# A change to a kernel

A Trainium2 kernel in raw Bass. Each change is traced through the code before it is run; then its result is given, and at the end why.

## The inputs

From the reference program:

~~~python
kernel_name = 'mk_dlrm_tower_d1_rec_r8_5c25bf'
~~~

The reference program's inputs, by name, type and shape:

~~~text
dense_ctx: float32 [1024, 16]
ids: int32 [1024, 39]
tbl_0: float32 [12500, 16]
tbl_1: float32 [1250, 16]
tbl_2: float32 [1000, 16]
tbl_3: float32 [12500, 16]
tbl_4: float32 [12500, 16]
tbl_5: float32 [12500, 16]
tbl_6: float32 [125000, 16]
tbl_7: float32 [125000, 16]
tbl_8: float32 [125000, 16]
tbl_9: float32 [125000, 16]
tbl_10: float32 [1250, 16]
tbl_11: float32 [125000, 16]
tbl_12: float32 [1000, 16]
tbl_13: float32 [1000, 16]
tbl_14: float32 [125000, 16]
tbl_15: float32 [1000, 16]
tbl_16: float32 [1250, 16]
tbl_17: float32 [125000, 16]
tbl_18: float32 [12500, 16]
tbl_19: float32 [12500, 16]
tbl_20: float32 [1000, 16]
tbl_21: float32 [1000, 16]
tbl_22: float32 [125000, 16]
tbl_23: float32 [1250, 16]
tbl_24: float32 [1000, 16]
tbl_25: float32 [1250, 16]
tbl_26: float32 [1250, 16]
tbl_27: float32 [125000, 16]
tbl_28: float32 [12500, 16]
tbl_29: float32 [1250, 16]
tbl_30: float32 [125000, 16]
tbl_31: float32 [1000, 16]
tbl_32: float32 [12500, 16]
tbl_33: float32 [1000, 16]
tbl_34: float32 [1000, 16]
tbl_35: float32 [12500, 16]
tbl_36: float32 [125000, 16]
tbl_37: float32 [1250, 16]
tbl_38: float32 [1250, 16]
W_top1: float32 [400, 512]
b_top1: float32 [512]
W_top2: float32 [512, 256]
b_top2: float32 [256]
W_top3: float32 [256, 1]
L0_rec_f0: float32 [1521, 128]
L0_rec_f1: float32 [4992, 128]
L0_rec_f2: float32 [4992, 128]
~~~

## The kernel

This version passes the check below.

~~~python
from contextlib import ExitStack
import numpy as np
import concourse.bass as bass
from concourse import mybir
F32 = mybir.dt.float32
F32R = mybir.dt.float32r
U32 = mybir.dt.uint32
ALU = mybir.AluOpType
ACT = mybir.ActivationFunctionType
AX_X = mybir.AxisListType.X
P = 128
B, F, D, G = 1024, 39, 16, 128
H1, H2 = 512, 256
DENSE = 16
TB = P // D
TILES = 4
GCOLS = TILES * P
BATCH = P
GROUPS = BATCH * D // GCOLS
STEPS = GROUPS * TILES
NBATCH = B // BATCH
NGROUP = GROUPS * NBATCH
SHIFTS = F // 2 + 1
SPT = P // F
KT = -(-SHIFTS // SPT)
KR = SPT * F
FX = F + 1
SHIFTED = 16 * (SHIFTS + SPT)
FB = 4
BANKS = -(-F // FB)
RING = 5
ACT_BANKS = (0, 3, 5, 8)
NA = len(ACT_BANKS)
DVE_BANKS = tuple(q for q in range(BANKS) if q not in ACT_BANKS)
MACS = sum(min(FB, F - FB * q) for q in DVE_BANKS)
CHAINS = 2
TERMS = NA * FB
W1_CHUNKS = 3
S3_BANK, X1_BANK, MISC_BANK = 5, 6, 7
SPLIT = (0, 1, 2, 3)
NS = len(SPLIT)
CIN1_ORDER = (0, 1, 4, 5, 6, 2, 3)
PRODUCTS = ((0, 1), (0, 4), (0, 7), (1, 1), (1, 4), (1, 7), (2, 1))
SCALARS = (1, 0)
S3_AT = 5
HIGHS = ((0, 6), (0, 9), (1, 2), (1, 5))
POOL_LOWS = {0: (0, 1), 1: (2, 3)}
CIN1 = ((1, 6), (1, 9), (2, 2), (2, 5), (2, 8), (3, 1), (3, 3))
STORE_X1, SPLIT_X1 = (3, 4), (3, 5)
CIN3 = (7, 8, 9)
L1_BANKS = ((6, 0, 1, 2), (3, 4, 0, 1))
L2_BANKS = ((6, 2), (3, 4))
L3_BANKS = (5, 2)
ROWS_AT = (9, 3)
TURNS = ((9, 7), (10, 0), (10, 4), (10, 8))
TREE = (8, 4, 2)
def layout_constants():
    mask = (np.arange(P)[:, None] // D == np.arange(TB)[None, :]).astype(np.float32)
    return mask, np.eye(P, dtype=np.float32)
def rows_of(k):
    return min(SPT, SHIFTS - SPT * k) * F
def pair_rows():
    s = np.arange(SHIFTS)[:, None]
    f = np.arange(F)[None, :]
    g = (f + s) % F
    return (f * F + g).reshape(-1), (g * F + f)[1:].reshape(-1)
def cin_tower(nc, dense_ctx, ids, tables, w_top1, b_top1, w_top2, b_top2, w_top3,
              w0_pair, w0_mirror, f1, f2, c_mask, c_eye, out):
    with ExitStack() as ctx:
        def sb(name, shape, dt=F32):
            return ctx.enter_context(nc.sbuf_tensor(name, shape, dt))
        def sem(name):
            return ctx.enter_context(nc.semaphore(name))
        w1_high = sb("w1_high", [P, F * G], F32R)
        w1_low = sb("w1_low", [P, F * G], F32R)
        w2 = sb("w2", [P, F, G])
        w0 = sb("w0", [KR, KT, G])
        w0_high = sb("w0_high", [KR, NS, G], F32R)
        w0_low = sb("w0_low", [KR, NS, G], F32R)
        mask = sb("mask", [P, TB])
        eye = sb("eye", [P, P])
        ids_now = sb("ids_now", [P, F], U32)
        x0_in = sb("x0_in", [P, F, D])
        x0_rows = sb("x0_rows", [P, 2, F * D])
        x0_cols = sb("x0_cols", [2 * F, BATCH * D])
        x0_copy = sb("x0_copy", [KR, GCOLS])
        prods = sb("prods", [P, KT, GCOLS])
        prods_high = sb("prods_high", [KR, NS, GCOLS], F32R)
        prods_low = sb("prods_low", [KR, NS, GCOLS], F32R)
        x1_high = sb("x1_high", [P, 2, GCOLS], F32R)
        x1_low = sb("x1_low", [P, 2, GCOLS], F32R)
        x0_scal = sb("x0_scal", [P, 2, TILES, FX])
        x0_diag = sb("x0_diag", [P, 2, TB, FX])
        terms = sb("terms", [P, 2, TERMS, G])
        x2 = sb("x2", [P, 2, G])
        s3 = sb("s3", [P, FX, BATCH])
        r1 = sb("r1", [P, B])
        r2 = sb("r2", [P, B])
        r3 = sb("r3", [P, B])
        wt1 = sb("wt1", [P, 3, H1])
        wt1_dense = sb("wt1_dense", [DENSE, H1])
        wt2 = sb("wt2", [P, H1 // P, H2])
        wt3 = sb("wt3", [P, H2 // P])
        bt1 = sb("bt1", [P, H1 // P])
        bt2 = sb("bt2", [P, H2 // P])
        dense_rows = sb("dense_rows", [P, NBATCH, DENSE])
        dense_t = sb("dense_t", [DENSE, B])
        w1_raw = s3[:, :, :].rearrange("p f b -> p (f b)")[:, 0:F * G]
        terms_flat = terms[:, :, :, :].rearrange("p a t g -> p (a t g)")
        w0_a, w0_b = (terms_flat[0:KR, i * KT * G:(i + 1) * KT * G] for i in range(2))
        h1 = terms_flat[:, 0:2 * H1 // P * 512].rearrange("p (h c n) -> p h c n", h=2, c=H1 // P)
        h2 = prods[:, 0:2 * H2 // P, :].rearrange("p (h c) n -> p h c n", h=2)
        y_row = x0_cols[0:1, 0:B]
        ps = ctx.enter_context(nc.psum_tensor("ps", [P, 8, 512], F32))
        s_ids = sem("ids_loaded")
        s_const = sem("constants_loaded")
        s_w1 = [sem(f"w1_loaded{c}") for c in range(W1_CHUNKS)]
        s_w0 = sem("w0_loaded")
        s_w2 = sem("w2_loaded")
        s_top = sem("mlp_weights_loaded")
        s_gather = sem("rows_gathered")
        s_ones = sem("ones_set")
        s_w1h = sem("w1_high_ready")
        s_w1l = sem("w1_low_ready")
        s_w0s = sem("w0_folded")
        s_w0h = sem("w0_high_ready")
        s_w0l = sem("w0_low_ready")
        s_rows = sem("rows_put_aside")
        s_turn = sem("x0_transposed")
        s_cols = sem("x0_cols_stored")
        s_shift = sem("shifted_rows_loaded")
        s_prod = sem("products_ready")
        s_high = sem("product_highs_ready")
        s_low1 = sem("product_lows_ready")
        s_x1 = sem("x1_summed")
        s_x1h = sem("x1_high_ready")
        s_x1l = sem("x1_low_ready")
        s_r1 = sem("r1_ready")
        s_st = sem("scalars_turned")
        s_scal = sem("scalars_stored")
        s_y = sem("y_bank_ready")
        s_ya = sem("y_bank_scaled")
        s_mac = sem("macs_done")
        s_tree = sem("partial_adds")
        s_x2 = sem("x2_ready")
        s_diag = sem("x0_diag_ready")
        s_s3 = sem("s3_summed")
        s_s3e = sem("s3_stored")
        s_l3 = sem("r3_summed")
        s_r = sem("r2_r3_stored")
        s_den = sem("dense_turned")
        s_dene = sem("dense_stored")
        s_h1 = sem("h1_summed")
        s_h1e = sem("h1_stored")
        s_h2 = sem("h2_summed")
        s_h2e = sem("h2_stored")
        s_out = sem("y_summed")
        s_oute = sem("y_stored")
        s_done = sem("output_written")
        CREDIT_A, CREDIT_MAC, CREDIT_X2, CREDIT_S3, CREDIT_S3E, CREDIT_R = NA, MACS, 2, 2, 1, 1
        def banks_before(kind, n):
            t, q = divmod(n, BANKS)
            return t * len(kind) + sum(1 for k in kind if k < q)
        def macs_before(n):
            t, q = divmod(n, BANKS)
            return t * MACS + sum(min(FB, F - FB * k) for k in DVE_BANKS if k < q)
        def prologue_then_batches(eng, step, prologue, tail):
            prologue()
            for u in range(2):
                step(0, u, False)
            with eng.Fori(0, NBATCH - 1) as bt:
                for u in range(2, STEPS + 2):
                    step(bt, u, False)
            for u in range(2, STEPS):
                step(NBATCH - 1, u, True)
            tail(NBATCH - 1)
        block = ctx.enter_context(nc.Block())
        @block.sync
        def _(sp):
            sp.dma_start(ids_now[:, :], ids[0:BATCH, :].bitcast(U32)).then_inc(s_ids, 16)
            sp.dma_start(w0_a.rearrange("r (k m) -> r k m", m=G), w0_pair.rearrange("k r m -> r k m")).then_inc(s_w0, 16)
            sp.dma_start(w0_b.rearrange("r (k m) -> r k m", m=G), w0_mirror.rearrange("k r m -> r k m")).then_inc(s_w0, 16)
            f1_v = f1.rearrange("(f g) m -> g f m", g=G)
            n = F // W1_CHUNKS
            for c in range(W1_CHUNKS):
                sp.dma_start(w1_raw[:, c * n * G:(c + 1) * n * G].rearrange("p (f m) -> p f m", m=G),
                             f1_v[:, c * n:(c + 1) * n, :]).then_inc(s_w1[c], 16)
            sp.dma_start(w2[:, :, :], f2.rearrange("(f g) m -> g f m", g=G)).then_inc(s_w2, 16)
            def load_ids(bt):
                sp.wait_ge(s_gather, bt * (16 * F))
                sp.dma_start(ids_now[:, :], ids[bass.ds(bt * BATCH, BATCH), :].bitcast(U32)) \
                    .then_inc(s_ids, 16)
            def shift(gf, j):
                if j > 0:
                    sp.wait_ge(s_x1, gf)
                at = j % GROUPS * GCOLS
                for i in range(SPT):
                    sp.dma_start(x0_copy[i * F:(i + 1) * F, :], x0_cols[0:F, at:at + GCOLS]) \
                        .then_inc(s_shift, 16)
                for n in range(SHIFTS):
                    k, i = divmod(n, SPT)
                    sp.dma_start(prods[i * F:(i + 1) * F, k, :], x0_cols[n:n + F, at:at + GCOLS]) \
                        .then_inc(s_shift, 16)
            load_ids(1)
            sp.wait_ge(s_cols, 1)
            shift(0, 0)
            with sp.Fori(0, NBATCH - 2) as bt:
                for j in range(1, GROUPS):
                    shift(bt * GROUPS + j, j)
                load_ids(bt + 2)
                shift(bt * GROUPS + GROUPS, GROUPS)
            for gf in range((NBATCH - 2) * GROUPS + 1, NGROUP):
                shift(gf, gf % GROUPS or GROUPS)
            for h in range(2):
                sp.wait_ge(s_oute, h + 1)
                sp.dma_start(out.rearrange("b o -> o b")[:, h * 512:(h + 1) * 512],
                             y_row[:, h * 512:(h + 1) * 512]).then_inc(s_done, 16)
            sp.wait_ge(s_done, 32)
        @block.gpsimd
        def _(pool):
            pool.sem_inc(s_x2, CREDIT_X2)
            def gather(f):
                pool.indirect_dma_start(
                    out=x0_in[:, f, :], out_offset=None, in_=tables[f],
                    in_offset=bass.IndirectOffsetOnAxis(ap=ids_now[:, f:f + 1], axis=0),
                ).then_inc(s_gather, 16)
            def split_low(gf, i):
                pool.wait_ge(s_high, gf * NS + i + 1)
                nc.gpsimd.tensor_tensor(prods_low[:, i, :], prods[0:KR, SPLIT[i], :],
                                        prods_high[:, i, :].bitcast(F32), ALU.subtract).then_inc(s_low1, 1)
            def prologue():
                pool.wait_ge(s_ids, 16)
                for f in range(F):
                    gather(f)
                for i in range(NS):
                    split_low(0, i)
            def add_up(bt, u, front=True):
                gf = bt * GROUPS + u // TILES + 1
                if front:
                    for i in POOL_LOWS.get(u % TILES, ()):
                        split_low(gf, i)
                t = terms[:, u % 2]
                pool.wait_ge(s_ya, bt * (STEPS * NA) + NA * (u + 1) + CREDIT_A)
                pool.wait_ge(s_mac, bt * (STEPS * MACS) + MACS * (u + 1) + CREDIT_MAC)
                for i, n in enumerate(TREE):
                    if i:
                        pool.wait_ge(s_tree, bt * (STEPS * len(TREE)) + len(TREE) * u + i)
                    nc.gpsimd.tensor_tensor(t[:, 0:n], t[:, 0:n], t[:, n:2 * n], ALU.add).then_inc(s_tree, 1)
                pool.wait_ge(s_tree, bt * (STEPS * len(TREE)) + len(TREE) * (u + 1))
                pool.wait_ge(s_s3, bt * STEPS + u - 1 + CREDIT_S3)
                nc.gpsimd.tensor_tensor(x2[:, u % 2], t[:, 0], t[:, 1], ALU.add).then_inc(s_x2, 1)
            def share(done, n, steps):
                left = F - done
                return range(done + left * n // steps, done + left * (n + 1) // steps)
            prologue()
            pool.wait_ge(s_ids, 2 * 16)
            pool.wait_ge(s_rows, 1)
            wanted, ahead = ROWS_AT[0], 12
            for f in range(ahead):
                gather(f)
            for u in range(wanted):
                if u < wanted - 1:
                    for f in share(ahead, u, wanted - 1):
                        gather(f)
                add_up(0, u)
            with pool.Fori(0, NBATCH - 2) as bt:
                pool.wait_ge(s_ids, (bt + 3) * 16)
                pool.wait_ge(s_rows, bt + 2)
                add_up(bt, wanted)
                for n in range(STEPS - 1):
                    for f in share(0, n, STEPS - 1):
                        gather(f)
                    add_up(bt, wanted + 1 + n)
            for u in range(wanted, 2 * STEPS):
                add_up(NBATCH - 2, u, u < 2 * STEPS - TILES)
        @block.tensor
        def _(pe):
            pe.sem_inc(s_s3, CREDIT_S3)
            def may_turn(bt, r):
                if r == 0:
                    pe.wait_ge(s_rows, bt + 2)
                    pe.wait_ge(s_scal, bt * GROUPS + GROUPS)
                else:
                    pe.wait_ge(s_cols, (bt + 1) * 4 + r)
            def turn(r, bank):
                rows = x0_rows[:, :, :].rearrange("p t (f d) -> p (t f) d", d=D)
                for i in range(4):
                    mm = nc.tensor.transpose(ps[0:2 * F, bank, i * P:(i + 1) * P],
                                             rows[:, :, 4 * r + i], eye[:, :])
                mm.then_inc(s_turn, 1)
            def turn_scalars(gf, j):
                pe.wait_ge(s_const, 16 * 2)
                pe.wait_ge(s_scal, gf)
                if j == GROUPS:
                    pe.wait_ge(s_cols, gf + 4)
                for t in range(TILES):
                    at = (j % GROUPS * TILES + t) * P
                    mm = nc.tensor.transpose(ps[:, MISC_BANK, t * F:(t + 1) * F],
                                             x0_cols[0:F, at:at + P], eye[0:F, 0:F])
                mm.then_inc(s_st, 1)
            def cin1(gf, k, first=False, cols=None):
                if k == CIN1_ORDER[0] and not first:
                    pe.wait_ge(s_r1, gf)
                rows = rows_of(k)
                if k in SPLIT:
                    i = SPLIT.index(k)
                    pe.wait_ge(s_low1, gf * NS + i + 1)
                    passes = ((w0_high[:, i, :], prods_high[:, i, :]), (w0_low[:, i, :], prods_high[:, i, :]),
                              (w0_high[:, i, :], prods_low[:, i, :]))
                else:
                    pe.wait_ge(s_prod, gf * KT + k + 1)
                    passes = ((w0[0:rows, k, :], prods[0:rows, k, :]),)
                if cols is not None:
                    pe.wait_ge(s_cols, cols)
                for n, (w, x) in enumerate(passes):
                    mm = nc.tensor.matmul(ps[:, X1_BANK, :], w, x, start=(k == CIN1_ORDER[0] and n == 0),
                                          stop=(k == CIN1_ORDER[-1] and n == len(passes) - 1))
                if k == CIN1_ORDER[-1]:
                    mm.then_inc(s_x1, 1)
            def cin2(bt, u, q, turn_next):
                n = BANKS * u + q
                old = n - RING
                if old % BANKS in ACT_BANKS:
                    pe.wait_ge(s_ya, bt * (STEPS * NA) + banks_before(ACT_BANKS, old + 1) + CREDIT_A)
                else:
                    pe.wait_ge(s_mac, bt * (STEPS * MACS) + macs_before(old + 1) + CREDIT_MAC)
                if u % TILES == 0 and q == 0:
                    pe.wait_ge(s_x1h, bt * GROUPS + u // TILES + 1)
                    pe.wait_ge(s_x1l, bt * GROUPS + u // TILES + 1)
                par, at = u // TILES % 2, u % TILES * P
                width = min(FB, F - FB * q) * G
                y = ps[:, n % RING, 0:width]
                high = w1_high[:, q * FB * G:q * FB * G + width]
                low = w1_low[:, q * FB * G:q * FB * G + width]
                nc.tensor.matmul(y, x1_high[:, par, at:at + P], high, start=True, stop=False)
                nc.tensor.matmul(y, x1_high[:, par, at:at + P], low, start=False, stop=False)
                if turn_next:
                    may_turn(bt, TURNS.index((u, q)))
                nc.tensor.matmul(y, x1_low[:, par, at:at + P], high, start=False, stop=True) \
                    .then_inc(s_y, 1)
            def sum_s3(bt, u):
                pe.wait_ge(s_x2, bt * STEPS + u - 1 + CREDIT_X2)
                pe.wait_ge(s_diag, bt * STEPS + u - 1)
                pe.wait_ge(s_s3e, bt * STEPS + u - 2 + CREDIT_S3E)
                nc.tensor.matmul(ps[:, S3_BANK, 0:TB * FX], x2[:, u % 2, :],
                                 x0_diag[:, u % 2].rearrange("p b f -> p (b f)"),
                                 start=True, stop=True).then_inc(s_s3, 1)
            def cin3(bt, lo, hi, scalars=NGROUP):
                if lo == 0:
                    pe.wait_ge(s_s3e, bt * STEPS + STEPS + CREDIT_S3E)
                    pe.wait_ge(s_scal, scalars)
                for f in range(lo, hi):
                    mm = nc.tensor.matmul(ps[:, MISC_BANK, 0:BATCH], w2[:, f, :], s3[:, f, :],
                                          start=(f == 0), stop=(f == F - 1))
                if hi == F:
                    mm.then_inc(s_l3, 1)
            def prologue():
                pe.wait_ge(s_const, 16 * 2)
                pe.wait_ge(s_top, 16 * 7)
                for c in range(NBATCH // 4):
                    for i in range(4):
                        mm = nc.tensor.transpose(ps[0:DENSE, c, i * P:(i + 1) * P],
                                                 dense_rows[:, 4 * c + i, :], eye[:, :])
                    mm.then_inc(s_den, 1)
                pe.wait_ge(s_dene, NBATCH // 4)
                pe.wait_ge(s_rows, 1)
                for r in range(4):
                    turn(r, r)
                pe.wait_ge(s_cols, 1)
                turn_scalars(0, 0)
                pe.wait_ge(s_w0s, 1)
                pe.wait_ge(s_w0h, NS)
                pe.wait_ge(s_w0l, NS)
                for k in CIN1_ORDER:
                    cin1(0, k, True)
                pe.wait_ge(s_w1h, W1_CHUNKS)
                pe.wait_ge(s_w1l, W1_CHUNKS)
                pe.wait_ge(s_cols, 4)
                pe.wait_ge(s_w2, 16)
            def step(bt, u, last):
                tile, j = u % TILES, u // TILES + 1
                front = not (last and j == GROUPS)
                gf = bt * GROUPS + j
                for q in range(BANKS):
                    turns = not last and (u, q) in TURNS
                    if (tile, q) == SCALARS and j == 2:
                        pe.wait_ge(s_r, bt * 2 + CREDIT_R)
                    cin2(bt, u, q, turns)
                    if q == S3_AT and u >= 2:
                        sum_s3(bt, u)
                    if turns:
                        turn(TURNS.index((u, q)), MISC_BANK)
                    if front and (tile, q) == SCALARS:
                        turn_scalars(gf, j)
                    if front and (tile, q) in CIN1:
                        n = CIN1.index((tile, q))
                        cin1(gf, CIN1_ORDER[n], False, bt * 4 + 8 if n == KT - 1 and j == GROUPS - 1 and not last else None)
                    if u == STEPS + 1 and q in CIN3:
                        part = CIN3.index(q)
                        cin3(bt, F * part // len(CIN3), F * (part + 1) // len(CIN3), gf + 1)
            def layer1(h):
                cols = slice(h * 512, (h + 1) * 512)
                terms1 = [(wt1_dense, dense_t)] + [(wt1[:, k, :], x) for k, x in enumerate((r1, r2, r3))]
                for c, bank in enumerate(L1_BANKS[h]):
                    if h == 0 and bank < RING:
                        pe.wait_ge(s_ya, NBATCH * STEPS * NA + CREDIT_A)
                        pe.wait_ge(s_mac, NBATCH * STEPS * MACS + CREDIT_MAC)
                    for k, (w, x) in enumerate(terms1):
                        mm = nc.tensor.matmul(ps[:, bank, :], w[:, c * P:(c + 1) * P], x[:, cols],
                                              start=(k == 0), stop=(k == len(terms1) - 1))
                    mm.then_inc(s_h1, 1)
            def layer2(h):
                for c, bank in enumerate(L2_BANKS[h]):
                    for k in range(H1 // P):
                        if c == 0:
                            pe.wait_ge(s_h1e, 4 * h + k + 1)
                        mm = nc.tensor.matmul(ps[:, bank, :], wt2[:, k, c * P:(c + 1) * P],
                                              h1[:, h, k, :], start=(k == 0), stop=(k == H1 // P - 1))
                    mm.then_inc(s_h2, 1)
            def layer3(h):
                for k in range(H2 // P):
                    pe.wait_ge(s_h2e, 2 * h + k + 1)
                    mm = nc.tensor.matmul(ps[0:1, L3_BANKS[h], :], wt3[:, k:k + 1], h2[:, h, k, :],
                                          start=(k == 0), stop=(k == H2 // P - 1))
                mm.then_inc(s_out, 1)
            def tail(bt):
                sum_s3(bt, STEPS)
                pe.wait_ge(s_r1, NGROUP)
                layer1(0)
                sum_s3(bt, STEPS + 1)
                layer2(0)
                cin3(bt, 0, F)
                layer3(0)
                pe.wait_ge(s_r, 2 * NBATCH + CREDIT_R)
                layer1(1)
                layer2(1)
                layer3(1)
            prologue_then_batches(pe, step, prologue, tail)
        @block.scalar
        def _(act):
            act.dma_start(eye[:, :], c_eye[:, :]).then_inc(s_const, 16)
            act.dma_start(mask[:, :], c_mask[:, :]).then_inc(s_const, 16)
            act.dma_start(wt1[:, :, :], w_top1[0:3 * P, :].rearrange("(k p) n -> p k n", p=P)) \
                .then_inc(s_top, 16)
            act.dma_start(wt1_dense[:, :], w_top1[3 * P:3 * P + DENSE, :]).then_inc(s_top, 16)
            act.dma_start(wt2[:, :, :], w_top2.rearrange("(k p) n -> p k n", p=P)).then_inc(s_top, 16)
            act.dma_start(wt3[:, :], w_top3[:, :]).then_inc(s_top, 16)
            act.dma_start(bt1[:, :], b_top1[:, :]).then_inc(s_top, 16)
            act.dma_start(bt2[:, :], b_top2[:, :]).then_inc(s_top, 16)
            act.dma_start(dense_rows[:, :, :], dense_ctx.rearrange("(c p) k -> p c k", p=P)) \
                .then_inc(s_top, 16)
            act.sem_inc(s_ya, CREDIT_A)
            act.sem_inc(s_s3e, CREDIT_S3E)
            act.sem_inc(s_r, CREDIT_R)
            def put_aside(bt):
                act.wait_ge(s_gather, (bt + 1) * (16 * F))
                nc.scalar.activation(
                    x0_rows[:, :, :],
                    x0_in[:, :, :].rearrange("p f d -> p (f d)").unsqueeze(1).to_broadcast([P, 2, F * D]),
                    ACT.Copy).then_inc(s_rows, 1)
            def store_cols(bt, r):
                if r == 0:
                    act.wait_ge(s_shift, bt * (GROUPS * SHIFTED))
                act.wait_ge(s_turn, bt * 4 + r + 1)
                nc.scalar.activation(
                    x0_cols[:, :].rearrange("k (b d) -> k d b", d=D)[:, 4 * r:4 * r + 4, :],
                    ps[0:2 * F, MISC_BANK, :].rearrange("k (d b) -> k d b", d=4), ACT.Copy).then_inc(s_cols, 1)
            def store_first_cols(samples, n):
                act.wait_ge(s_turn, 4)
                nc.scalar.activation(
                    x0_cols[:, :].rearrange("k (b d) -> k d b", d=D)[:, :, samples],
                    ps[0:2 * F, 0:4, :].rearrange("k r (d b) -> k (r d) b", d=4)[:, :, samples],
                    ACT.Copy).then_inc(s_cols, n)
            def store_scalars(gf, j, guard):
                act.wait_ge(s_st, gf + 1)
                if guard:
                    act.wait_ge(s_diag, (gf - 1) * TILES)
                nc.scalar.activation(x0_scal[:, j % 2, :, 0:F],
                                     ps[:, MISC_BANK, 0:TILES * F].rearrange("p (t f) -> p t f", f=F),
                                     ACT.Copy).then_inc(s_scal, 1)
            def split_high(gf, i):
                act.wait_ge(s_prod, gf * KT + SPLIT[i] + 1)
                nc.scalar.activation(prods_high[:, i, :], prods[0:KR, SPLIT[i], :], ACT.Copy).then_inc(s_high, 1)
            def store_x1(gf, j):
                act.wait_ge(s_x1, gf + 1)
                nc.scalar.activation(x1_high[:, j % 2, :], ps[:, X1_BANK, :], ACT.Copy).then_inc(s_x1h, 1)
            def scale(bt, u, q):
                if q == ACT_BANKS[0]:
                    act.wait_ge(s_x2, bt * STEPS + u - 1 + CREDIT_X2)
                    if u % TILES == 0:
                        act.wait_ge(s_scal, bt * GROUPS + u // TILES + 1)
                act.wait_ge(s_y, bt * (STEPS * BANKS) + BANKS * u + q + 1)
                for i in range(FB):
                    f = FB * q + i
                    op = nc.scalar.activation(
                        terms[:, u % 2, FB * ACT_BANKS.index(q) + i, :],
                        ps[:, (BANKS * u + q) % RING, i * G:(i + 1) * G], ACT.Copy,
                        scale=x0_scal[:, u // TILES % 2, u % TILES, f:f + 1])
                op.then_inc(s_ya, 1)
            def store_s3(bt, u):
                if u == 2:
                    act.wait_ge(s_r, bt * 2 + CREDIT_R)
                act.wait_ge(s_s3, bt * STEPS + u - 1 + CREDIT_S3)
                at = (u - 2) * TB
                nc.scalar.activation(s3[:, :, at:at + TB],
                                     ps[:, S3_BANK, 0:TB * FX].rearrange("p (b f) -> p f b", f=FX),
                                     ACT.Copy).then_inc(s_s3e, 1)
            def store_r(bt):
                act.wait_ge(s_s3e, bt * STEPS + STEPS + CREDIT_S3E)
                nc.scalar.activation(r2[:, bass.ds(bt * BATCH, BATCH)], s3[:, F, :], ACT.Copy).then_inc(s_r, 1)
                act.wait_ge(s_l3, bt + 1)
                nc.scalar.activation(r3[:, bass.ds(bt * BATCH, BATCH)], ps[:, MISC_BANK, 0:BATCH],
                                     ACT.Copy).then_inc(s_r, 1)
            def prologue():
                act.wait_ge(s_w0s, 1)
                for i, k in enumerate(SPLIT):
                    nc.scalar.activation(w0_high[:, i, :], w0[:, k, :], ACT.Copy).then_inc(s_w0h, 1)
                n = F // W1_CHUNKS * G
                for c in range(W1_CHUNKS):
                    act.wait_ge(s_w1[c], 16)
                    nc.scalar.activation(w1_high[:, c * n:(c + 1) * n], w1_raw[:, c * n:(c + 1) * n],
                                         ACT.Copy).then_inc(s_w1h, 1)
                for c in range(NBATCH // 4):
                    act.wait_ge(s_den, c + 1)
                    nc.scalar.activation(dense_t[:, c * 512:(c + 1) * 512], ps[0:DENSE, c, :],
                                         ACT.Copy).then_inc(s_dene, 1)
                put_aside(0)
                store_first_cols(slice(0, GCOLS // D), 1)
                act.wait_ge(s_ones, 1)
                store_scalars(0, 0, False)
                store_first_cols(slice(GCOLS // D, BATCH), 3)
                for i in range(NS):
                    split_high(0, i)
                store_x1(0, 0)
            def step(bt, u, last):
                tile, j = u % TILES, u // TILES + 1
                front = not (last and j == GROUPS)
                gf = bt * GROUPS + j
                for q in range(BANKS):
                    if q in ACT_BANKS:
                        scale(bt, u, q)
                    if q == S3_AT + 1 and u >= 2:
                        store_s3(bt, u)
                    if not last and (u, q) == ROWS_AT:
                        put_aside(bt + 1)
                    if not last and (u, q) in TURNS:
                        store_cols(bt + 1, TURNS.index((u, q)))
                    if front and (tile, q) == SCALARS:
                        store_scalars(gf, j, True)
                    if front and (tile, q) in HIGHS:
                        split_high(gf, HIGHS.index((tile, q)))
                    if front and (tile, q) == STORE_X1:
                        store_x1(gf, j)
                if u == STEPS + 1:
                    store_r(bt)
            def store_h1(h):
                for c, bank in enumerate(L1_BANKS[h]):
                    act.wait_ge(s_h1, 4 * h + c + 1)
                    nc.scalar.activation(h1[:, h, c, :], ps[:, bank, :], ACT.Relu,
                                         bias=bt1[:, c:c + 1]).then_inc(s_h1e, 1)
            def store_h2(h):
                for c, bank in enumerate(L2_BANKS[h]):
                    act.wait_ge(s_h2, 2 * h + c + 1)
                    nc.scalar.activation(h2[:, h, c, :], ps[:, bank, :], ACT.Relu,
                                         bias=bt2[:, c:c + 1]).then_inc(s_h2e, 1)
            def store_y(h):
                act.wait_ge(s_out, h + 1)
                nc.scalar.activation(y_row[:, h * 512:(h + 1) * 512], ps[0:1, L3_BANKS[h], :],
                                     ACT.Copy).then_inc(s_oute, 1)
            def tail(bt):
                store_s3(bt, STEPS)
                store_h1(0)
                store_s3(bt, STEPS + 1)
                store_h2(0)
                store_r(bt)
                store_y(0)
                store_h1(1)
                store_h2(1)
                store_y(1)
            prologue_then_batches(act, step, prologue, tail)
        @block.vector
        def _(dve):
            dve.sem_inc(s_mac, CREDIT_MAC)
            def multiply(gf, k):
                if k == 0:
                    dve.wait_ge(s_shift, gf * SHIFTED + SHIFTED)
                rows = rows_of(k)
                nc.vector.tensor_tensor(prods[0:rows, k, :], prods[0:rows, k, :], x0_copy[0:rows, :],
                                        ALU.mult).then_inc(s_prod, 1)
            def split_x1(gf, j):
                dve.wait_ge(s_x1h, gf + 1)
                nc.vector.tensor_tensor(x1_low[:, j % 2, :], ps[:, X1_BANK, :],
                                        x1_high[:, j % 2, :].bitcast(F32), ALU.subtract).then_inc(s_x1l, 1)
                nc.vector.tensor_reduce(r1[:, bass.ds(gf * (GCOLS // D), GCOLS // D)],
                                        ps[:, X1_BANK, :].rearrange("p (b d) -> p b d", d=D),
                                        AX_X, ALU.add).then_inc(s_r1, 1)
            def mac(bt, u, q):
                if q == DVE_BANKS[0]:
                    dve.wait_ge(s_ya, bt * (STEPS * NA) + NA * u + 1 + CREDIT_A)
                    if u % TILES == 0:
                        dve.wait_ge(s_scal, bt * GROUPS + u // TILES + 1)
                dve.wait_ge(s_y, bt * (STEPS * BANKS) + BANKS * u + q + 1)
                done = macs_before(q)
                for i in range(min(FB, F - FB * q)):
                    f, n = FB * q + i, done + i
                    acc = terms[:, u % 2, n % CHAINS, :]
                    y = ps[:, (BANKS * u + q) % RING, i * G:(i + 1) * G]
                    x0 = x0_scal[:, u // TILES % 2, u % TILES, f:f + 1]
                    if n >= CHAINS:
                        dve.wait_ge(s_mac, bt * (STEPS * MACS) + MACS * u + n - CHAINS + 1 + CREDIT_MAC)
                    nc.vector.scalar_tensor_tensor(out=acc, in0=y, scalar=x0, in1=acc, op0=ALU.mult,
                                                   op1=ALU.add).then_inc(s_mac, 1)
            def diagonal(bt, u):
                dve.wait_ge(s_s3, bt * STEPS + u - 2 + CREDIT_S3)
                t = u - 1
                nc.vector.tensor_tensor(
                    x0_diag[:, t % 2],
                    x0_scal[:, t // TILES % 2, t % TILES, :].unsqueeze(1).to_broadcast([P, TB, FX]),
                    mask[:, :].unsqueeze(2).to_broadcast([P, TB, FX]), ALU.mult).then_inc(s_diag, 1)
            def prologue():
                nc.vector.memset(x0_scal[:, :, :, :], 1.0).then_inc(s_ones, 1)
                dve.wait_ge(s_w0, 32)
                nc.vector.tensor_tensor(w0[:, :, :].rearrange("r k m -> r (k m)"), w0_a, w0_b, ALU.add) \
                    .then_inc(s_w0s, 1)
                dve.wait_ge(s_w0h, NS)
                for i, k in enumerate(SPLIT):
                    nc.vector.tensor_tensor(w0_low[:, i, :], w0[:, k, :], w0_high[:, i, :].bitcast(F32),
                                            ALU.subtract).then_inc(s_w0l, 1)
                n = F // W1_CHUNKS * G
                for c in range(W1_CHUNKS):
                    dve.wait_ge(s_w1h, c + 1)
                    nc.vector.tensor_tensor(w1_low[:, c * n:(c + 1) * n], w1_raw[:, c * n:(c + 1) * n],
                                            w1_high[:, c * n:(c + 1) * n].bitcast(F32), ALU.subtract) \
                        .then_inc(s_w1l, 1)
                for k in range(KT):
                    multiply(0, k)
                split_x1(0, 0)
            def step(bt, u, last):
                tile, j = u % TILES, u // TILES + 1
                front = not (last and j == GROUPS)
                gf = bt * GROUPS + j
                for q in range(BANKS):
                    if q in DVE_BANKS:
                        mac(bt, u, q)
                    if q == 2 and u >= 1:
                        diagonal(bt, u)
                    if front and (tile, q) in PRODUCTS:
                        multiply(gf, PRODUCTS.index((tile, q)))
                    if front and (tile, q) == SPLIT_X1:
                        split_x1(gf, j)
            prologue_then_batches(dve, step, prologue, lambda bt: diagonal(bt, STEPS))
TOP = ("W_top1", "b_top1", "W_top2", "b_top2", "W_top3")
def kernel(**inputs):
    import concourse.bacc as bacc
    from concourse.bass_utils import run_bass_kernel_spmd
    rows, mirror = pair_rows()
    f0 = np.asarray(inputs["L0_rec_f0"])
    w0_pair = np.zeros((KT * KR, G), f0.dtype)
    w0_pair[:SHIFTS * F] = f0[rows]
    w0_mirror = np.zeros((KT * KR, G), f0.dtype)
    w0_mirror[F:SHIFTS * F] = f0[mirror]
    c_mask, c_eye = layout_constants()
    named = {"dense_ctx": inputs["dense_ctx"], "ids": inputs["ids"]}
    named |= {f"tbl_{f}": inputs[f"tbl_{f}"] for f in range(F)}
    named |= {name: inputs[name] for name in TOP}
    for name in ("b_top1", "b_top2", "W_top3"):
        named[name] = np.asarray(inputs[name]).reshape(-1, P).T
    named |= {"w0_pair": w0_pair.reshape(KT, KR, G), "w0_mirror": w0_mirror.reshape(KT, KR, G),
              "f1": inputs["L0_rec_f1"], "f2": inputs["L0_rec_f2"],
              "c_mask": c_mask, "c_eye": c_eye}
    nc = bacc.Bacc("TRN2", target_bir_lowering=False, num_devices=1)
    arrays, ap = {}, {}
    for name, x in named.items():
        a = np.ascontiguousarray(x)
        arrays["in_" + name] = a
        ap[name] = nc.dram_tensor("in_" + name, a.shape, mybir.dt.from_np(a.dtype), kind="ExternalInput").ap()
    out = nc.dram_tensor("out_y", (B, 1), F32, kind="ExternalOutput").ap()
    cin_tower(nc, ap["dense_ctx"], ap["ids"], [ap[f"tbl_{f}"] for f in range(F)],
              *[ap[name] for name in TOP], ap["w0_pair"], ap["w0_mirror"], ap["f1"], ap["f2"],
              ap["c_mask"], ap["c_eye"], out)
    r = run_bass_kernel_spmd(nc, [arrays], core_ids=[0])
    return r.results[0]["out_y"]
~~~

## The check

Each version is built for the chip and then run in the instruction-level simulator with its race detector on. The run must end, and the outputs must be finite and agree with the reference within bounds. A version can fail by a data race, a semaphore race, a deadlock, NaN or inf, wrong values, a read of memory that it has not written, or a refusal by the build. The simulator fills memory that was never written with NaN and refuses most reads of bytes that still belong to an earlier tile.

## Change 1, to the kernel above

~~~diff
--- before.py
+++ after.py
@@ -25,7 +25,8 @@
 KT = -(-SHIFTS // SPT)
 KR = SPT * F
 FX = F + 1
-SHIFTED = 16 * (SHIFTS + SPT)
+CYCLIC = KR + KT - 1
+MOVED = 16 * (KT - 1)
 FB = 4
 BANKS = -(-F // FB)
 RING = 5
@@ -57,13 +58,11 @@
 def layout_constants():
     mask = (np.arange(P)[:, None] // D == np.arange(TB)[None, :]).astype(np.float32)
     return mask, np.eye(P, dtype=np.float32)
-def rows_of(k):
-    return min(SPT, SHIFTS - SPT * k) * F
 def pair_rows():
-    s = np.arange(SHIFTS)[:, None]
-    f = np.arange(F)[None, :]
-    g = (f + s) % F
-    return (f * F + g).reshape(-1), (g * F + f)[1:].reshape(-1)
+    k, i, f = np.ogrid[:KT, :SPT, :F]
+    g, h = (f - KT * i) % F, (f + k) % F
+    apart = KT * i + k + 0 * f
+    return g * F + h, h * F + g, apart
 def cin_tower(nc, dense_ctx, ids, tables, w_top1, b_top1, w_top2, b_top2, w_top3,
               w0_pair, w0_mirror, f1, f2, c_mask, c_eye, out):
     with ExitStack() as ctx:
@@ -81,9 +80,9 @@
         eye = sb("eye", [P, P])
         ids_now = sb("ids_now", [P, F], U32)
         x0_in = sb("x0_in", [P, F, D])
-        x0_rows = sb("x0_rows", [P, 2, F * D])
-        x0_cols = sb("x0_cols", [2 * F, BATCH * D])
-        x0_copy = sb("x0_copy", [KR, GCOLS])
+        x0_rows = sb("x0_rows", [P, CYCLIC * D])
+        x0_cols = sb("x0_cols", [CYCLIC, BATCH * D])
+        x0_first = sb("x0_first", [KR, 2, GCOLS])
         prods = sb("prods", [P, KT, GCOLS])
         prods_high = sb("prods_high", [KR, NS, GCOLS], F32R)
         prods_low = sb("prods_low", [KR, NS, GCOLS], F32R)
@@ -128,7 +127,8 @@
         s_rows = sem("rows_put_aside")
         s_turn = sem("x0_transposed")
         s_cols = sem("x0_cols_stored")
-        s_shift = sem("shifted_rows_loaded")
+        s_first = [sem(f"first_factor_moved{i}") for i in range(2)]
+        s_moved = sem("second_factors_moved")
         s_prod = sem("products_ready")
         s_high = sem("product_highs_ready")
         s_low1 = sem("product_lows_ready")
@@ -190,27 +190,32 @@
                 sp.wait_ge(s_gather, bt * (16 * F))
                 sp.dma_start(ids_now[:, :], ids[bass.ds(bt * BATCH, BATCH), :].bitcast(U32)) \
                     .then_inc(s_ids, 16)
-            def shift(gf, j):
+            def move_first(j):
+                at = j % GROUPS * GCOLS
+                for i in range(SPT):
+                    row = -KT * i % F
+                    sp.dma_start(x0_first[i * F:(i + 1) * F, j % 2, :], x0_cols[row:row + F, at:at + GCOLS]) \
+                        .then_inc(s_first[j % 2], 16)
+            def move(gf, j):
                 if j > 0:
                     sp.wait_ge(s_x1, gf)
+                if j % GROUPS == 0:
+                    move_first(j)
                 at = j % GROUPS * GCOLS
-                for i in range(SPT):
-                    sp.dma_start(x0_copy[i * F:(i + 1) * F, :], x0_cols[0:F, at:at + GCOLS]) \
-                        .then_inc(s_shift, 16)
-                for n in range(SHIFTS):
-                    k, i = divmod(n, SPT)
-                    sp.dma_start(prods[i * F:(i + 1) * F, k, :], x0_cols[n:n + F, at:at + GCOLS]) \
-                        .then_inc(s_shift, 16)
+                for k in range(1, KT):
+                    sp.dma_start(prods[0:KR, k, :], x0_cols[k:k + KR, at:at + GCOLS]).then_inc(s_moved, 16)
+                if j % GROUPS < GROUPS - 1:
+                    move_first(j + 1)
             load_ids(1)
-            sp.wait_ge(s_cols, 1)
-            shift(0, 0)
+            sp.wait_ge(s_cols, 4)
+            move(0, 0)
             with sp.Fori(0, NBATCH - 2) as bt:
                 for j in range(1, GROUPS):
-                    shift(bt * GROUPS + j, j)
+                    move(bt * GROUPS + j, j)
                 load_ids(bt + 2)
-                shift(bt * GROUPS + GROUPS, GROUPS)
+                move(bt * GROUPS + GROUPS, GROUPS)
             for gf in range((NBATCH - 2) * GROUPS + 1, NGROUP):
-                shift(gf, gf % GROUPS or GROUPS)
+                move(gf, gf % GROUPS or GROUPS)
             for h in range(2):
                 sp.wait_ge(s_oute, h + 1)
                 sp.dma_start(out.rearrange("b o -> o b")[:, h * 512:(h + 1) * 512],
@@ -254,7 +259,7 @@
                 return range(done + left * n // steps, done + left * (n + 1) // steps)
             prologue()
             pool.wait_ge(s_ids, 2 * 16)
-            pool.wait_ge(s_rows, 1)
+            pool.wait_ge(s_rows, 2)
             wanted, ahead = ROWS_AT[0], 12
             for f in range(ahead):
                 gather(f)
@@ -265,7 +270,7 @@
                 add_up(0, u)
             with pool.Fori(0, NBATCH - 2) as bt:
                 pool.wait_ge(s_ids, (bt + 3) * 16)
-                pool.wait_ge(s_rows, bt + 2)
+                pool.wait_ge(s_rows, bt * 2 + 4)
                 add_up(bt, wanted)
                 for n in range(STEPS - 1):
                     for f in share(0, n, STEPS - 1):
@@ -278,14 +283,14 @@
             pe.sem_inc(s_s3, CREDIT_S3)
             def may_turn(bt, r):
                 if r == 0:
-                    pe.wait_ge(s_rows, bt + 2)
+                    pe.wait_ge(s_rows, bt * 2 + 4)
                     pe.wait_ge(s_scal, bt * GROUPS + GROUPS)
                 else:
                     pe.wait_ge(s_cols, (bt + 1) * 4 + r)
             def turn(r, bank):
-                rows = x0_rows[:, :, :].rearrange("p t (f d) -> p (t f) d", d=D)
+                rows = x0_rows[:, :].rearrange("p (f d) -> p f d", d=D)
                 for i in range(4):
-                    mm = nc.tensor.transpose(ps[0:2 * F, bank, i * P:(i + 1) * P],
+                    mm = nc.tensor.transpose(ps[0:CYCLIC, bank, i * P:(i + 1) * P],
                                              rows[:, :, 4 * r + i], eye[:, :])
                 mm.then_inc(s_turn, 1)
             def turn_scalars(gf, j):
@@ -301,7 +306,6 @@
             def cin1(gf, k, first=False, cols=None):
                 if k == CIN1_ORDER[0] and not first:
                     pe.wait_ge(s_r1, gf)
-                rows = rows_of(k)
                 if k in SPLIT:
                     i = SPLIT.index(k)
                     pe.wait_ge(s_low1, gf * NS + i + 1)
@@ -309,7 +313,7 @@
                               (w0_high[:, i, :], prods_low[:, i, :]))
                 else:
                     pe.wait_ge(s_prod, gf * KT + k + 1)
-                    passes = ((w0[0:rows, k, :], prods[0:rows, k, :]),)
+                    passes = ((w0[:, k, :], prods[0:KR, k, :]),)
                 if cols is not None:
                     pe.wait_ge(s_cols, cols)
                 for n, (w, x) in enumerate(passes):
@@ -363,7 +367,7 @@
                                                  dense_rows[:, 4 * c + i, :], eye[:, :])
                     mm.then_inc(s_den, 1)
                 pe.wait_ge(s_dene, NBATCH // 4)
-                pe.wait_ge(s_rows, 1)
+                pe.wait_ge(s_rows, 2)
                 for r in range(4):
                     turn(r, r)
                 pe.wait_ge(s_cols, 1)
@@ -454,22 +458,23 @@
             act.sem_inc(s_r, CREDIT_R)
             def put_aside(bt):
                 act.wait_ge(s_gather, (bt + 1) * (16 * F))
-                nc.scalar.activation(
-                    x0_rows[:, :, :],
-                    x0_in[:, :, :].rearrange("p f d -> p (f d)").unsqueeze(1).to_broadcast([P, 2, F * D]),
-                    ACT.Copy).then_inc(s_rows, 1)
+                rows = x0_in[:, :, :].rearrange("p f d -> p (f d)")
+                nc.scalar.activation(x0_rows[:, 0:SPT * F * D].rearrange("p (t x) -> p t x", t=SPT),
+                                     rows.unsqueeze(1).to_broadcast([P, SPT, F * D]), ACT.Copy).then_inc(s_rows, 1)
+                nc.scalar.activation(x0_rows[:, SPT * F * D:], rows[:, 0:(CYCLIC - SPT * F) * D],
+                                     ACT.Copy).then_inc(s_rows, 1)
             def store_cols(bt, r):
                 if r == 0:
-                    act.wait_ge(s_shift, bt * (GROUPS * SHIFTED))
+                    act.wait_ge(s_moved, bt * (GROUPS * MOVED))
                 act.wait_ge(s_turn, bt * 4 + r + 1)
                 nc.scalar.activation(
                     x0_cols[:, :].rearrange("k (b d) -> k d b", d=D)[:, 4 * r:4 * r + 4, :],
-                    ps[0:2 * F, MISC_BANK, :].rearrange("k (d b) -> k d b", d=4), ACT.Copy).then_inc(s_cols, 1)
+                    ps[0:CYCLIC, MISC_BANK, :].rearrange("k (d b) -> k d b", d=4), ACT.Copy).then_inc(s_cols, 1)
             def store_first_cols(samples, n):
                 act.wait_ge(s_turn, 4)
                 nc.scalar.activation(
                     x0_cols[:, :].rearrange("k (b d) -> k d b", d=D)[:, :, samples],
-                    ps[0:2 * F, 0:4, :].rearrange("k r (d b) -> k (r d) b", d=4)[:, :, samples],
+                    ps[0:CYCLIC, 0:4, :].rearrange("k r (d b) -> k (r d) b", d=4)[:, :, samples],
                     ACT.Copy).then_inc(s_cols, n)
             def store_scalars(gf, j, guard):
                 act.wait_ge(s_st, gf + 1)
@@ -581,12 +586,16 @@
         @block.vector
         def _(dve):
             dve.sem_inc(s_mac, CREDIT_MAC)
-            def multiply(gf, k):
+            def multiply(bt, j, k):
+                gf = bt * GROUPS + j
                 if k == 0:
-                    dve.wait_ge(s_shift, gf * SHIFTED + SHIFTED)
-                rows = rows_of(k)
-                nc.vector.tensor_tensor(prods[0:rows, k, :], prods[0:rows, k, :], x0_copy[0:rows, :],
-                                        ALU.mult).then_inc(s_prod, 1)
+                    dve.wait_ge(s_first[j % 2], (bt * (GROUPS // 2) + j // 2 + 1) * (16 * SPT))
+                if k == 1:
+                    dve.wait_ge(s_moved, (gf + 1) * MOVED)
+                at = j % GROUPS * GCOLS
+                second = prods[0:KR, k, :] if k else x0_cols[0:KR, at:at + GCOLS]
+                nc.vector.tensor_tensor(prods[0:KR, k, :], second, x0_first[:, j % 2, :], ALU.mult) \
+                    .then_inc(s_prod, 1)
             def split_x1(gf, j):
                 dve.wait_ge(s_x1h, gf + 1)
                 nc.vector.tensor_tensor(x1_low[:, j % 2, :], ps[:, X1_BANK, :],
@@ -633,7 +642,7 @@
                                             w1_high[:, c * n:(c + 1) * n].bitcast(F32), ALU.subtract) \
                         .then_inc(s_w1l, 1)
                 for k in range(KT):
-                    multiply(0, k)
+                    multiply(0, 0, k)
                 split_x1(0, 0)
             def step(bt, u, last):
                 tile, j = u % TILES, u // TILES + 1
@@ -645,7 +654,7 @@
                     if q == 2 and u >= 1:
                         diagonal(bt, u)
                     if front and (tile, q) in PRODUCTS:
-                        multiply(gf, PRODUCTS.index((tile, q)))
+                        multiply(bt, j, PRODUCTS.index((tile, q)))
                     if front and (tile, q) == SPLIT_X1:
                         split_x1(gf, j)
             prologue_then_batches(dve, step, prologue, lambda bt: diagonal(bt, STEPS))
@@ -653,19 +662,18 @@
 def kernel(**inputs):
     import concourse.bacc as bacc
     from concourse.bass_utils import run_bass_kernel_spmd
-    rows, mirror = pair_rows()
+    rows, mirror, apart = pair_rows()
     f0 = np.asarray(inputs["L0_rec_f0"])
-    w0_pair = np.zeros((KT * KR, G), f0.dtype)
-    w0_pair[:SHIFTS * F] = f0[rows]
-    w0_mirror = np.zeros((KT * KR, G), f0.dtype)
-    w0_mirror[F:SHIFTS * F] = f0[mirror]
+    zero = np.zeros((), f0.dtype)
+    w0_pair = np.where((apart < SHIFTS)[..., None], f0[rows], zero).reshape(KT, KR, G)
+    w0_mirror = np.where(((apart > 0) & (apart < SHIFTS))[..., None], f0[mirror], zero).reshape(KT, KR, G)
     c_mask, c_eye = layout_constants()
     named = {"dense_ctx": inputs["dense_ctx"], "ids": inputs["ids"]}
     named |= {f"tbl_{f}": inputs[f"tbl_{f}"] for f in range(F)}
     named |= {name: inputs[name] for name in TOP}
     for name in ("b_top1", "b_top2", "W_top3"):
         named[name] = np.asarray(inputs[name]).reshape(-1, P).T
-    named |= {"w0_pair": w0_pair.reshape(KT, KR, G), "w0_mirror": w0_mirror.reshape(KT, KR, G),
+    named |= {"w0_pair": w0_pair, "w0_mirror": w0_mirror,
               "f1": inputs["L0_rec_f1"], "f2": inputs["L0_rec_f2"],
               "c_mask": c_mask, "c_eye": c_eye}
     nc = bacc.Bacc("TRN2", target_bir_lowering=False, num_devices=1)
~~~

### Trace

1. Hunks in order.
- Constants: `SHIFTED` is replaced by `CYCLIC = KR + KT - 1` = 117+6 = 123 and `MOVED = 16 * (KT - 1)` = 96.
- `rows_of` is dropped. `pair_rows` gives index grids of shape (7,3,39) plus `apart`.
- Buffers: `x0_rows` [128,1968], `x0_cols` [123,2048], `x0_first` [117,2,512] in place of `x0_copy`.
- Semaphores: `s_shift` becomes `s_first[0..1]` and `s_moved`.
- sync: `move_first` and `move` replace `shift`; the wait before `move(0, 0)` is `s_cols` 4.
- gpsimd and tensor: `s_rows` counts double; `turn` writes 123 partitions of PSUM; `cin1` uses 117 rows for every k.
- scalar: `put_aside` has two activations; the column stores cover 123 rows; the wait moves to `s_moved`.
- vector: `multiply(bt, j, k)`; k=0 reads `x0_cols` directly.
- Host: weights are masked by `apart`.

2. Do weights and products still pair up? Row i*39+f of `x0_first` comes from `x0_cols[row+f]` with row = 0, 32, 25 for i = 0, 1, 2, so it holds feature (f-7i)%39 = g. The second factor is `x0_cols[k + 39i + f]`, feature (f+k)%39 = h. So h-g = 7i+k = `apart`, running 0..20. `apart < SHIFTS` zeroes 20, and `apart > 0` drops the mirror of the diagonal. Each unordered pair of 39 features appears once over distances 0..19. The weights f0[g*39+h] and f0[h*39+g] match, and the reshape (7,3,39,128) to (7,117,128) keeps row i*39+f. The values agree.

3. Is every row of `x0_cols` filled? `put_aside` writes columns 0..1871 as three copies of 624, then 1872..1967 from `rows[:, 0:96]`, which is features 0..5. `turn` views 123 features by 16 and writes ps[0:123]; the stores copy 0:123. The largest DMA source is k=6: rows 6..122. The largest first-factor source is 32..70. All are inside, all written.

4. Space: growth is 2880 for `x0_rows` plus 2048 for `x0_first`. A running sum through w1, w2, w0 and its splits gives 67584; through `x0_first` 90940; through `prods_low` 121660; through `terms` 150076; through r3 183868; through `dense_t` 200796 bytes. The Trainium skill's SBUF page leaves about 208 KiB. About 12 KB remains.

5. `s_rows`. put_aside(b) leaves 2(b+1). The pool prologue and the PE prologue wait 2. Inside the loop put_aside(bt+1) leaves 2bt+4, which both `bt * 2 + 4` waits name. So x0_in is not gathered over before both activations have read it. Is `x0_rows` overwritten while being transposed? ACT has passed `s_turn` for the previous batch in the store before the next put_aside, so no.

6. `s_first` counts. Group 0: parity 0, 48; wait (0+0+1)*48. Group 1: `move(0,0)` ends with move_first(1), parity 1, 48; wait (0+0+1)*48. Group 2 is issued in move(1,1): parity 0 reaches 96; wait (0+1+1)*48. Group 3: parity 1 reaches 96, wait 96. j=3 issues none ahead. j=4 starts with move_first(4): parity 0 reaches 144; wait (bt*2+2+1)*48 = 144 at bt=0. It ends with move_first(5), column 512, parity 1, 144. DVE at u=16 has j=5: wait (0+2+1)*48 = 144, column 5%4*512 = 512, slot 1. At the next trip, u=2, bt=1, j=1: wait (2+0+1)*48 = 144, though only k=6 is left there. At the end gf=31 has j=3, and no front work follows.

7. Could two groups' increments mix on one semaphore? Group g+2 on a parity is issued after `s_x1 >= g+1`. That needs cin1(g), whose operands need all multiplies of g, which passed the wait for g. For `s_moved`, move(g+1) waits `s_x1 >= g+1`, after multiply(g,1) passed (g+1)*96. No partial counts can satisfy a wait.

8. Slot reuse of `x0_first`: move(gf) writes group gf+1's slot, last read by group gf-1. `s_x1 >= gf` means cin1(gf-1) finished; it consumed s_prod for k=4,5,6 and s_low1 for 0..3, hence all seven multiplies. Likewise prods[k>=1] is free, as split_high and split_low of that group are behind s_low1.

9. Suspicion: prods[0] is now written by DVE with only `s_first` as its wait, and that DMA was issued after `s_x1 >= gf-1`, one group too early. May group gf-1's split_high or split_low still read prods[0]? DVE's own order answers. split_x1(gf-1) runs before multiply(gf,0) and waits `s_x1h >= gf`; store_x1 waits `s_x1 >= gf`; that needs cin1(gf-1) whole, behind s_low1. For gf=1 the prologue's split_x1(0,0) does it. Ordered.

10. Does DVE's read of x0_cols follow its write? Batch 0: sync waits `s_cols` 4 before both move_first(0) and move_first(1). Next batch: cin1 of group 4bt+3 waits `bt * 4 + 8` on s_cols before its last matmuls, and move(4bt+4, 4) waits `s_x1 >= 4bt+4`. The DMA's completion carries this to DVE.

11. Suspicion: besides `s_turn`, store_cols(bt+1, 0) waits only `s_moved >= (bt+1)*384`. That covers second factors of groups up to 4bt+3, but not DVE's direct read for group 4bt+3. ACT reaches this at u=9, q=7. Earlier, at u=8, q=6, split_high(4bt+3, 0) waited `s_prod >= (4bt+3)*7+1`, so multiply(4bt+3, 0) had completed, and it had itself waited for move_first(3). The PE's read for turn_scalars is behind may_turn's `s_scal`. The overwrite is ordered.

12. PSUM: bank 7 now takes 123 partitions instead of 78. Turn 0 follows `s_scal >= 4bt+4`, later turns follow s_cols, and turn_scalars with j=4 waits `s_cols >= 4bt+8`. These waits cover the whole bank, since turn_scalars already filled 128 partitions.

13. Prologue hang? s_cols 4 comes from ACT after store_scalars(0,0), which needs s_st from PE, needing `s_cols` 1 and s_scal 0. None depends on sync's moves. load_ids keeps its place before move j=4, and the gathers it awaits also precede put_aside. No cycle.

14. Operands: DVE inputs x0_cols[0:117] and x0_first both start at partition 0, so the two-quadrant hazard is absent. cin1 reads prods[0:117], all written; rows with zero weight hold finite products. `y_row` overwrites x0_cols after layer1's `s_r1` 32. No leftover uses of `rows_of`, `s_shift` or `x0_copy` show.

15. Weighing: no fault found. The riskiest access is DVE's direct read of `x0_cols` against store_cols, closed by split_high's `act.wait_ge(s_prod, gf * KT + SPLIT[i] + 1)` earlier on ACT. The forecast is that it passes.

Verdict before the run: it passes the check (chance of passing: 89 in 100).

### Result

The version passed the check.

## Why change 1 passed

A near version failed with a semaphore race:

~~~text
SemaphoreRace: SP (I-71) increments semaphore 118:first_factor_moved from 48 to 64 and is not ordered after DVE (I-4982)'s wait for it >= 48, which can be met by SP (I-62) (incremented it to 16), SP (I-63) (incremented it to 32), SP (I-64) (incremented it to 48) and also by SP (I-63) (incremented it to 32), SP (I-64) (incremented it to 48) and this update: on hardware the wait may pass after either.
~~~

From that version to this one:

~~~diff
--- before.py
+++ after.py
@@ -128,5 +128,5 @@
         s_turn = sem("x0_transposed")
         s_cols = sem("x0_cols_stored")
-        s_first = sem("first_factor_moved")
+        s_first = [sem(f"first_factor_moved{i}") for i in range(2)]
         s_moved = sem("second_factors_moved")
         s_prod = sem("products_ready")
@@ -196,5 +196,5 @@
                     row = -KT * i % F
                     sp.dma_start(x0_first[i * F:(i + 1) * F, j % 2, :], x0_cols[row:row + F, at:at + GCOLS]) \
-                        .then_inc(s_first, 16)
+                        .then_inc(s_first[j % 2], 16)
             def move(gf, j):
                 if j > 0:
@@ -587,7 +587,8 @@
         def _(dve):
             dve.sem_inc(s_mac, CREDIT_MAC)
-            def multiply(gf, j, k):
+            def multiply(bt, j, k):
+                gf = bt * GROUPS + j
                 if k == 0:
-                    dve.wait_ge(s_first, (gf + 1) * (16 * SPT))
+                    dve.wait_ge(s_first[j % 2], (bt * (GROUPS // 2) + j // 2 + 1) * (16 * SPT))
                 if k == 1:
                     dve.wait_ge(s_moved, (gf + 1) * MOVED)
@@ -654,5 +655,5 @@
                         diagonal(bt, u)
                     if front and (tile, q) in PRODUCTS:
-                        multiply(gf, j, PRODUCTS.index((tile, q)))
+                        multiply(bt, j, PRODUCTS.index((tile, q)))
                     if front and (tile, q) == SPLIT_X1:
                         split_x1(gf, j)
~~~

`move(0, 0)` issues group 0's three first-factor copies, six `prods` copies and group 1's first three with no wait between them, so both groups are in flight together. A DMA's increments count engines that finish independently, and the DMA page says two DMAs in flight on one semaphore can fill each other's count.

The near version did this: the wait for 48 could be met by I-62, I-63 and I-64, or by I-63, I-64 and I-71, I-71 likely being group 1's first copy. On a chip DVE could then multiply with part of `x0_first` slot 0 still stale (not run there).

Here `.then_inc(s_first[j % 2], 16)` sends group 1's increments to the other semaphore, and `multiply` waits on its own parity for `(bt * (GROUPS // 2) + j // 2 + 1) * (16 * SPT)`: 48, 96, 144 for groups 0, 2, 4.

The next group of a parity is ordered by `sp.wait_ge(s_x1, gf)`. Group g+2 is issued no earlier than `move` of g+1, after `s_x1 >= g+1`. That needs all seven products of group g, so DVE has passed its wait. Deciding rule: an increment outside the awaited set that can fill part of its count must be ordered after the wait, or after the increments that the wait counts.

The trace in hindsight. The forecast was right. Step 7 decided it: "group g+2 on a parity is issued after `s_x1 >= g+1`", with step 6's counts 48, 96, 144 for both parities. The recounts hold: 200796 bytes of SBUF leaving about 12,000, 96 per group on `s_moved`, 384 per batch, features up to row 122. Step 7 did not spell out that group 1 is issued with no wait beside group 0, the overlap that the two semaphores keep apart. The pass agrees with steps 9 and 11 on the two least direct orders, the early write of `prods[0]` and the overwrite of `x0_cols`. No step rested on left-out lines.

To carry over. When a change prefetches a buffer's next slot by DMA before the current slot's wait is met, check that no increment outside the awaited set can stand in for one that the wait counts (here each in-flight slot has its own semaphore), and that the slot's next reuse is issued only after the consumer passed the previous wait and finished reading the slot (here by `s_x1`).
